# Down-projection low-rank product: 128-column stationary operand, both hidden parts in one matmul, separate sum of the two halves

A Trainium2 kernel in raw Bass, reviewed for correctness before it was run.

## The reference

~~~python
import numpy as np
import jax
import jax.numpy as jnp
def _softmax(x, axis=-1):
    return jax.nn.softmax(x, axis=axis)
def _gelu(x):
    return jax.nn.gelu(x, approximate=True)
def _silu(x):
    return jax.nn.silu(x)
def _sigmoid(x):
    return jax.nn.sigmoid(x)
def _layernorm(x, axis=-1, eps=1e-05):
    m = jnp.mean(x, axis=axis, keepdims=True)
    v = jnp.var(x, axis=axis, keepdims=True)
    return (x - m) / jnp.sqrt(v + eps)
def _scatter_add(tgt, idx, src, axis=0):
    return tgt.at[idx].add(src)
def _segment_sum(src, seg, n):
    return jax.ops.segment_sum(src, seg, n)
kernel_name = 'mk_cond_resid_d4_seqx_r2_e8302c'
def setup_inputs(seed: int=0):
    np.random.seed(seed)
    _w = jnp.asarray
    def _rec_inputs():
        import jax
        import jax.numpy as jnp
        _rk = jax.random.key(seed)
        x = -0.000125 + 0.9999 * jax.random.normal(jax.random.fold_in(_rk, 1), (64, 128, 512), jnp.float32)
        _lenS = 128 - jax.random.randint(jax.random.fold_in(_rk, 7), (64,), 0, max(1, 128 // 4) + 1, jnp.int32)
        _lenS2 = 128 - jax.random.randint(jax.random.fold_in(_rk, 8), (64,), 0, max(1, 128 // 4) + 1, jnp.int32)
        fside_Bx2_0 = -2.90419 + 8.51931 * jax.random.normal(jax.random.fold_in(_rk, 11), (64, 2), jnp.float32)
        condB_angle = 0.0111926 + 0.196324 * jax.random.normal(jax.random.fold_in(_rk, 12), (64,), jnp.float32)
        itok_B_0_7 = jax.random.randint(jax.random.fold_in(_rk, 13), (64,), 0, 8, jnp.int32)
        itok_B_0_2 = jax.random.randint(jax.random.fold_in(_rk, 14), (64,), 0, 3, jnp.int32)
        itok_B_0_8 = jax.random.randint(jax.random.fold_in(_rk, 15), (64,), 0, 9, jnp.int32)
        return (x, fside_Bx2_0, condB_angle, itok_B_0_7, itok_B_0_2, itok_B_0_8)
    x, fside_Bx2_0, condB_angle, itok_B_0_7, itok_B_0_2, itok_B_0_8 = _rec_inputs()
    def _L0_cond_setup():
        import jax, jax.numpy as jnp
        import numpy as np
        B, H, W = (32, 512, 512)
        SCALE_DX = 1.0
        SCALE_ANGLE = 1.0
        def _rigid_transform(X, dx, angle):
            b, h, w = X.shape
            gx = jnp.arange(w, dtype=jnp.float32)[None, :] - w / 2.0
            gy = jnp.arange(h, dtype=jnp.float32)[:, None] - h / 2.0
            theta = angle * SCALE_ANGLE
            c = jnp.cos(theta)[:, None, None]
            s = jnp.sin(theta)[:, None, None]
            xp = c * gx - s * gy + dx[:, 0, None, None] * SCALE_DX
            yp = s * gx + c * gy + dx[:, 1, None, None] * SCALE_DX
            gx_n = yp / h * 2.0
            gy_n = xp / w * 2.0
            ix = (gx_n + 1.0) * 0.5 * (w - 1)
            iy = (gy_n + 1.0) * 0.5 * (h - 1)
            ix0 = jnp.floor(ix)
            iy0 = jnp.floor(iy)
            wx1 = ix - ix0
            wy1 = iy - iy0
            wx0 = 1.0 - wx1
            wy0 = 1.0 - wy1
            ix0i = ix0.astype(jnp.int32)
            iy0i = iy0.astype(jnp.int32)
            ix1i = ix0i + 1
            iy1i = iy0i + 1
            bidx = jnp.arange(b, dtype=jnp.int32)[:, None, None]
            def gather(yi, xi):
                valid = (xi >= 0) & (xi <= w - 1) & (yi >= 0) & (yi <= h - 1)
                xc = jnp.clip(xi, 0, w - 1)
                yc = jnp.clip(yi, 0, h - 1)
                return X[bidx, yc, xc] * valid.astype(X.dtype)
            out = gather(iy0i, ix0i) * (wy0 * wx0) + gather(iy0i, ix1i) * (wy0 * wx1) + gather(iy1i, ix0i) * (wy1 * wx0) + gather(iy1i, ix1i) * (wy1 * wx1)
            return out
        key = jax.random.key(seed)
        k1, k2, k3 = jax.random.split(key, 3)
        X = jax.random.normal(k1, (B, H, W), dtype=jnp.float32)
        dx = jax.random.normal(k2, (B, 2), dtype=jnp.float32) * 8.0
        angle = jax.random.normal(k3, (B,), dtype=jnp.float32) * 0.2
        return {'X': X, 'dx': dx, 'angle': angle}
    _L0_cond_all = _L0_cond_setup()
    _L0_cond_in = {k: v for k, v in _L0_cond_all.items() if k in ()}
    del _L0_cond_all
    def _L1_cond_setup():
        import jax, jax.numpy as jnp
        import numpy as np
        B, S, D, F = (32, 256, 512, 2048)
        R_COMMON, R_DOMAIN, E = (16, 16, 8)
        ALPHA = 2.0
        def _expert_lora(x, expert_ids, Wa, Wb):
            Ab = Wa[expert_ids]
            Bb = Wb[expert_ids]
            low = jnp.einsum('bsd,brd->bsr', x, Ab)
            return ALPHA * jnp.einsum('bsr,bor->bso', low, Bb)
        key = jax.random.key(seed)
        ks = jax.random.split(key, 12)
        sd = lambda k, shape: jax.random.normal(k, shape, dtype=jnp.float32) * (1.0 / np.sqrt(shape[-1]))
        return {'hidden_states': jax.random.normal(ks[0], (B, S, D), dtype=jnp.float32), 'expert_ids': jax.random.randint(ks[1], (B,), 0, E, dtype=jnp.int32), 'wi': sd(ks[2], (F, D)), 'wo': sd(ks[3], (D, F)), 'common_wi_a': sd(ks[4], (R_COMMON, D)), 'common_wi_b': sd(ks[5], (F, R_COMMON)), 'common_wo_a': sd(ks[6], (R_COMMON, F)), 'common_wo_b': sd(ks[7], (D, R_COMMON)), 'experts_wi_a': sd(ks[8], (E, R_DOMAIN, D)), 'experts_wi_b': sd(ks[9], (F, R_DOMAIN)) * jnp.ones((E, 1, 1)) * 0.0 + sd(ks[9], (E, F, R_DOMAIN)), 'experts_wo_a': sd(ks[10], (E, R_DOMAIN, F)), 'experts_wo_b': sd(ks[11], (E, D, R_DOMAIN))}
    _L1_cond_all = _L1_cond_setup()
    _L1_cond_in = {k: v for k, v in _L1_cond_all.items() if k in ('wi', 'wo', 'common_wi_a', 'common_wi_b', 'common_wo_a', 'common_wo_b', 'experts_wi_a', 'experts_wi_b', 'experts_wo_a', 'experts_wo_b')}
    del _L1_cond_all
    def _L2_cond_setup():
        import jax, jax.numpy as jnp
        import numpy as np
        NEG_INF = -1e+30
        key = jax.random.key(seed)
        k1, k2, k3, k4, k5 = jax.random.split(key, 5)
        B, S, D, A = (16, 512, 512, 128)
        hidden = jax.random.normal(k1, (B, S, D), dtype=jnp.float32)
        W1 = jax.random.normal(k2, (D, A), dtype=jnp.float32) / np.sqrt(D)
        b1 = jax.random.normal(k3, (A,), dtype=jnp.float32) * 0.01
        v = jax.random.normal(k4, (A,), dtype=jnp.float32) / np.sqrt(A)
        prompt_type_ids = jax.random.randint(k5, (B,), 0, 3, dtype=jnp.int32)
        return {'hidden': hidden, 'W1': W1, 'b1': b1, 'v': v, 'prompt_type_ids': prompt_type_ids}
    _L2_cond_all = _L2_cond_setup()
    _L2_cond_in = {k: v for k, v in _L2_cond_all.items() if k in ('W1', 'b1', 'v')}
    del _L2_cond_all
    def _L3_cond_setup():
        import jax, jax.numpy as jnp
        import numpy as np
        LN_EPS = 1e-05
        key = jax.random.key(seed)
        ks = jax.random.split(key, 8)
        B, S, H, A, L = (32, 1024, 512, 128, 10)
        return {'hidden_states': jax.random.normal(ks[0], (B, S, H), dtype=jnp.float32), 'language_ids': jax.random.randint(ks[1], (B,), 0, L, dtype=jnp.int64), 'W1': jax.random.normal(ks[2], (L, H, A), dtype=jnp.float32) * (1.0 / np.sqrt(H)), 'b1': jnp.zeros((L, A), dtype=jnp.float32), 'W2': jax.random.normal(ks[3], (L, A, H), dtype=jnp.float32) * (1.0 / np.sqrt(A)), 'b2': jnp.zeros((L, H), dtype=jnp.float32), 'gamma': jnp.ones((L, H), dtype=jnp.float32), 'beta': jnp.zeros((L, H), dtype=jnp.float32)}
    _L3_cond_all = _L3_cond_setup()
    _L3_cond_in = {k: v for k, v in _L3_cond_all.items() if k in ('W1', 'b1', 'W2', 'b2', 'gamma', 'beta')}
    del _L3_cond_all
    return {'x': x, 'fside_Bx2_0': fside_Bx2_0, 'condB_angle': condB_angle, 'itok_B_0_7': itok_B_0_7, 'itok_B_0_2': itok_B_0_2, 'itok_B_0_8': itok_B_0_8, 'L1_cond_wi': _L1_cond_in['wi'], 'L1_cond_wo': _L1_cond_in['wo'], 'L1_cond_common_wi_a': _L1_cond_in['common_wi_a'], 'L1_cond_common_wi_b': _L1_cond_in['common_wi_b'], 'L1_cond_common_wo_a': _L1_cond_in['common_wo_a'], 'L1_cond_common_wo_b': _L1_cond_in['common_wo_b'], 'L1_cond_experts_wi_a': _L1_cond_in['experts_wi_a'], 'L1_cond_experts_wi_b': _L1_cond_in['experts_wi_b'], 'L1_cond_experts_wo_a': _L1_cond_in['experts_wo_a'], 'L1_cond_experts_wo_b': _L1_cond_in['experts_wo_b'], 'L2_cond_W1': _L2_cond_in['W1'], 'L2_cond_b1': _L2_cond_in['b1'], 'L2_cond_v': _L2_cond_in['v'], 'L3_cond_W1': _L3_cond_in['W1'], 'L3_cond_b1': _L3_cond_in['b1'], 'L3_cond_W2': _L3_cond_in['W2'], 'L3_cond_b2': _L3_cond_in['b2'], 'L3_cond_gamma': _L3_cond_in['gamma'], 'L3_cond_beta': _L3_cond_in['beta']}
def reference(x, fside_Bx2_0, condB_angle, itok_B_0_7, itok_B_0_2, itok_B_0_8, L1_cond_wi, L1_cond_wo, L1_cond_common_wi_a, L1_cond_common_wi_b, L1_cond_common_wo_a, L1_cond_common_wo_b, L1_cond_experts_wi_a, L1_cond_experts_wi_b, L1_cond_experts_wo_a, L1_cond_experts_wo_b, L2_cond_W1, L2_cond_b1, L2_cond_v, L3_cond_W1, L3_cond_b1, L3_cond_W2, L3_cond_b2, L3_cond_gamma, L3_cond_beta):
    import jax
    import jax.numpy as jnp
    def _L0_cond_ref(X, dx, angle):
        import jax, jax.numpy as jnp
        import numpy as np
        B, H, W = (32, 512, 512)
        SCALE_DX = 1.0
        SCALE_ANGLE = 1.0
        def _rigid_transform(X, dx, angle):
            b, h, w = X.shape
            gx = jnp.arange(w, dtype=jnp.float32)[None, :] - w / 2.0
            gy = jnp.arange(h, dtype=jnp.float32)[:, None] - h / 2.0
            theta = angle * SCALE_ANGLE
            c = jnp.cos(theta)[:, None, None]
            s = jnp.sin(theta)[:, None, None]
            xp = c * gx - s * gy + dx[:, 0, None, None] * SCALE_DX
            yp = s * gx + c * gy + dx[:, 1, None, None] * SCALE_DX
            gx_n = yp / h * 2.0
            gy_n = xp / w * 2.0
            ix = (gx_n + 1.0) * 0.5 * (w - 1)
            iy = (gy_n + 1.0) * 0.5 * (h - 1)
            ix0 = jnp.floor(ix)
            iy0 = jnp.floor(iy)
            wx1 = ix - ix0
            wy1 = iy - iy0
            wx0 = 1.0 - wx1
            wy0 = 1.0 - wy1
            ix0i = ix0.astype(jnp.int32)
            iy0i = iy0.astype(jnp.int32)
            ix1i = ix0i + 1
            iy1i = iy0i + 1
            bidx = jnp.arange(b, dtype=jnp.int32)[:, None, None]
            def gather(yi, xi):
                valid = (xi >= 0) & (xi <= w - 1) & (yi >= 0) & (yi <= h - 1)
                xc = jnp.clip(xi, 0, w - 1)
                yc = jnp.clip(yi, 0, h - 1)
                return X[bidx, yc, xc] * valid.astype(X.dtype)
            out = gather(iy0i, ix0i) * (wy0 * wx0) + gather(iy0i, ix1i) * (wy0 * wx1) + gather(iy1i, ix0i) * (wy1 * wx0) + gather(iy1i, ix1i) * (wy1 * wx1)
            return out
        return _rigid_transform(X, dx, angle)
    def _L1_cond_ref(hidden_states, expert_ids, wi, wo, common_wi_a, common_wi_b, common_wo_a, common_wo_b, experts_wi_a, experts_wi_b, experts_wo_a, experts_wo_b):
        import jax, jax.numpy as jnp
        import numpy as np
        B, S, D, F = (32, 256, 512, 2048)
        R_COMMON, R_DOMAIN, E = (16, 16, 8)
        ALPHA = 2.0
        def _expert_lora(x, expert_ids, Wa, Wb):
            Ab = Wa[expert_ids]
            Bb = Wb[expert_ids]
            low = jnp.einsum('bsd,brd->bsr', x, Ab)
            return ALPHA * jnp.einsum('bsr,bor->bso', low, Bb)
        x = hidden_states
        hidden_i = jnp.einsum('bsd,fd->bsf', x, wi)
        hidden_i += ALPHA * jnp.einsum('bsr,fr->bsf', jnp.einsum('bsd,rd->bsr', x, common_wi_a), common_wi_b)
        hidden_i += _expert_lora(x, expert_ids, experts_wi_a, experts_wi_b)
        hidden_i = jax.nn.relu(hidden_i)
        hidden_o = jnp.einsum('bsf,df->bsd', hidden_i, wo)
        hidden_o += ALPHA * jnp.einsum('bsr,dr->bsd', jnp.einsum('bsf,rf->bsr', hidden_i, common_wo_a), common_wo_b)
        hidden_o += _expert_lora(hidden_i, expert_ids, experts_wo_a, experts_wo_b)
        return hidden_o
    def _L2_cond_ref(hidden, W1, b1, v, prompt_type_ids):
        import jax, jax.numpy as jnp
        import numpy as np
        NEG_INF = -1e+30
        B, S, D = hidden.shape
        attn_in = jnp.tanh(jnp.einsum('bsd,da->bsa', hidden, W1) + b1)
        scores = jnp.einsum('bsa,a->bs', attn_in, v)
        idx = jnp.arange(S)
        j = idx[:, None]
        l = idx[None, :]
        prefix_m = l <= j
        postfix_m = l >= j
        cloze_m = l != j
        pt = prompt_type_ids[:, None, None]
        mask = jnp.where(pt == 0, prefix_m[None], jnp.where(pt == 1, postfix_m[None], cloze_m[None]))
        masked_scores = jnp.where(mask, scores[:, None, :], NEG_INF)
        p = jax.nn.softmax(masked_scores, axis=-1)
        cnt = jnp.sum(mask, axis=-1).astype(hidden.dtype)
        pooled = jnp.einsum('bjl,bld->bjd', p, hidden) / cnt[..., None]
        return pooled
    def _L3_cond_ref(hidden_states, language_ids, W1, b1, W2, b2, gamma, beta):
        import jax, jax.numpy as jnp
        import numpy as np
        LN_EPS = 1e-05
        w1 = W1[language_ids]
        w2 = W2[language_ids]
        h = jnp.einsum('bsh,bha->bsa', hidden_states, w1) + b1[language_ids][:, None, :]
        h = jax.nn.relu(h)
        adapted = jnp.einsum('bsa,bah->bsh', h, w2) + b2[language_ids][:, None, :]
        x = hidden_states + adapted
        mean = jnp.mean(x, axis=-1, keepdims=True)
        var = jnp.mean(jnp.square(x - mean), axis=-1, keepdims=True)
        normed = (x - mean) * jax.lax.rsqrt(var + LN_EPS)
        return normed * gamma[language_ids][:, None, :] + beta[language_ids][:, None, :]
    x = x + _L0_cond_ref(x, fside_Bx2_0, condB_angle)
    x = x + _L1_cond_ref(x, itok_B_0_7, L1_cond_wi, L1_cond_wo, L1_cond_common_wi_a, L1_cond_common_wi_b, L1_cond_common_wo_a, L1_cond_common_wo_b, L1_cond_experts_wi_a, L1_cond_experts_wi_b, L1_cond_experts_wo_a, L1_cond_experts_wo_b)
    x = x + _L2_cond_ref(x, L2_cond_W1, L2_cond_b1, L2_cond_v, itok_B_0_2)
    x = x + _L3_cond_ref(x, itok_B_0_8, L3_cond_W1, L3_cond_b1, L3_cond_W2, L3_cond_b2, L3_cond_gamma, L3_cond_beta)
    return x
_drawn_inputs = setup_inputs
def setup_inputs(seed=0):
    import zlib
    import numpy as np
    out = dict(_drawn_inputs(seed))
    spreads = {'L3_cond_b1': (0.0, 2.0),
     'L3_cond_b2': (0.0, 2.0),
     'L3_cond_gamma': (1.0, 0.6),
     'L3_cond_beta': (0.0, 0.666)}
    factors = {'L2_cond_W1': 4.469, 'L2_cond_b1': 64.0, 'L2_cond_v': 3.937}
    for name, (base, spread) in spreads.items():
        noise = np.random.default_rng([zlib.crc32(name.encode()), seed]).standard_normal(out[name].shape)
        drawn = base * np.exp(spread * noise) if base else spread * noise
        out[name] = jnp.asarray(drawn.astype(out[name].dtype))
    for name, factor in factors.items():
        out[name] = (out[name] * factor).astype(out[name].dtype)
    return out
~~~

## The kernel before

This version passed the check below.

Parts that the change does not touch are left out, as marked.

~~~python
import numpy as np
import concourse.bass as bass
from concourse import mybir
from contextlib import ExitStack
T = 128
D = 512
F = 2048
KT = D // 128
FT = F // 128
E, R = 8, 16
NL = 10
A = 128
ALPHA = 2.0
EPS = 1e-5
BIG = 1e30
ACT_UP = 16.0
W_UP = 64.0
PS_DOWN = 1.0 / (ACT_UP * W_UP)
RING = 8
LAG = 6
PARTS = ((0, 0), (0, 1), (1, 0))
RY = (T - 1) / D
RX = (D - 1) / T
GP = 8
NG = 8
Q = GP * GP
HALF = Q // 2
LOADED = 32
TAPS = 3
SW, SS = 76, 32
LEFT = 2 * SS
NS = (D + LEFT) // SS + 1
PADY = 5
ROWS = 144
SLOT = NS * ROWS * SW
SLOTS = 4
RUN = 4 * SW + 44
OFF_MAX = 2 * SW + 39
NT = 3 * NG
XLO, XHI = -float(LEFT), float(D)
YLO, YHI = -float(PADY), float(T)
ALU = mybir.AluOpType
ACT = mybir.ActivationFunctionType
fp32, i32, f16, bf16 = mybir.dt.float32, mybir.dt.int32, mybir.dt.float16, mybir.dt.bfloat16
def build(nc, x, fside, angle, tok_expert, tok_prompt, tok_lang, wi, wo, cwi_a, cwi_b, cwo_a, cwo_b,
          ewi_a, ewi_b, ewo_a, ewo_b, aW1, ab1, av, lW1, lb1, lW2, lb2, lgamma, lbeta, out):
    B = x.shape[0]
    NP = B // 2
    ctx = ExitStack()
    with ctx:
        def sb(name, shape, dt=fp32):
            return ctx.enter_context(nc.sbuf_tensor(name, shape, dt))
        def sem(name):
            return ctx.enter_context(nc.semaphore(name))
        def ap(handle, offset, dims):
            return bass.AP(handle.tensor, offset, dims)
        strips = nc.dram_tensor("strips", (SLOTS, NS, ROWS, SW), fp32).ap()
        ia_dram = nc.dram_tensor("ia_dram", (E, 128, KT * 4 * R), f16).ap()
        ib_dram = nc.dram_tensor("ib_dram", (E, 2, 2, R, F), f16).ap()
        oa_dram = nc.dram_tensor("oa_dram", (E, 128, FT * 2 * R), f16).ap()
        ob_dram = nc.dram_tensor("ob_dram", (E, 4, R, 2 * D), f16).ap()
        frac_dram = nc.dram_tensor("frac_dram", (B, 2 * Q), fp32).ap()
        offs_dram = nc.dram_tensor("offs_dram", (B, Q), i32).ap()
        mask_dram = nc.dram_tensor("mask_dram", (3, T, T), fp32).ap()
        group_dram = nc.dram_tensor("group_dram", (128, B, NT), fp32).ap()
        wiT = sb("wiT", [128, 2, KT, F], f16)
        woT = sb("woT", [128, 2, FT, D], f16)
        N_IA, N_OA = KT * 4 * R, FT * 2 * R
        experts = sb("experts", [128, E * (N_IA + N_OA) + 2 * F + 2 * D], f16)
        cuts_all = np.cumsum([0, E * N_IA, 2 * F, E * N_OA, 2 * D]).tolist()
        ia_all, ib_all, oa_all, ob_all = (experts[:, a:b] for a, b in zip(cuts_all[:-1], cuts_all[1:]))
        cuts_now = np.cumsum([0, 2 * N_IA, F, 2 * N_OA, 2 * D]).tolist()
        ia_now, ib_now, oa_now, ob_now = (experts[:, a:b] for a, b in zip(cuts_now[:-1], cuts_now[1:]))
        ewiaT = ia_now.rearrange("p (k t s c) -> p k t s c", k=2, t=KT, s=2)
        ewibT = ib_now
        ewoaT = oa_now.rearrange("p (k t c) -> p k t c", k=2, t=FT)
        ewobT = ob_now.rearrange("p (s d) -> p s d", s=2)
        aw1 = sb("aw1", [128, KT, A])
        ab1c = sb("ab1c", [A, 1])
        avc = sb("avc", [A, 1])
        vneg = sb("vneg", [A, T])
        lb2_parts = sb("lb2_parts", [96, D], bf16)
        ident = sb("ident", [128, 128])
        prompt_mask = sb("prompt_mask", [T, 3, T])
        is_prefix = sb("is_prefix", [128, B])
        is_postfix = sb("is_postfix", [128, B])
        inv_count = sb("inv_count", [128, B])
        lb1_img = sb("lb1_img", [A, B])
        lang_hot = sb("lang_hot", [128, B])
        lang_row = sb("lang_row", [1, B], i32)
        expert_row = sb("expert_row", [1, B], i32)
        prompt_row = sb("prompt_row", [1, B], i32)
        N_WIN, N_PROD, N_TAPS = 2 * NG * RUN, TAPS * TAPS * D // 2, 2 * TAPS * D
# ... lines 94 to 99 left out
        group_now = sb("group_now", [128, SLOTS, NT])
        frac_pix = sb("frac_pix", [128, SLOTS, 2 * Q])
        offs = sb("offs", [1, SLOTS, Q], i32)
        offs_now = sb("offs_now", [1, Q], i32)
        gather_now = sb("gather_now", [128, 2, NG], i32)
        no_offset = sb("no_offset", [128, NG], i32)
        group_all = work[:, 0:B * NT].rearrange("p (b c) -> p b c", c=NT)
        frac_all = group_all[:, :, 0:2 * NG].rearrange("p b (x g) -> p b x g", x=2)
        gather_all = group_all[:, :, 2 * NG:NT].bitcast(i32)
        xs = sb("xs", [T, 2, 2, D])
        x1T = sb("x1T", [128, 2, KT, 2 * T], f16)
        hidden = sb("hidden", [128, 4, 2 * T])
        hidden_parts = sb("hidden_parts", [128, 2, RING, 2 * T], f16)
        low_i = sb("low_i", [128, 2 * T], f16)
        low_o = sb("low_o", [128, 2 * T], f16)
        x2 = sb("x2", [T, 2, 2, D])
        xT = sb("xT", [128, 2, KT, T])
        att = sb("att", [A, 2, T])
        masked = sb("masked", [T, 2, T])
        probs = sb("probs", [T, 2, T])
        probsT = sb("probsT", [T, 2, T])
        hA = att
        neg_max = sb("neg_max", [T, 2])
        row_sum = sb("row_sum", [T, 2])
        pool_scale = sb("pool_scale", [T, 2])
        stats = sb("stats", [T, 2, 6])
        mv = sb("mv", [T, 2, 2])
        rstd = sb("rstd", [T, 2])
        lb1_now = sb("lb1_now", [A, 2])
        lang_now = sb("lang_now", [96, 2, T], bf16)
        var_eps = sb("var_eps", [T, 2])
# ... lines 131 to 138 left out
        NA = B + 1
        ang = sb("ang", [128, NA])
        sincos = sb("sincos", [128, 2, NA])
        trig = sb("trig", [128, 2, NA])
        part_i = sb("part_i", [128, 2], i32)
        part = sb("part", [128, 4])
        pixel_i = warp_sum[:, 0:2 * Q].bitcast(i32).rearrange("p (a q) -> p a q", a=2)
        group_i = warp_sum[:, 2 * Q:2 * Q + 2 * NG].bitcast(i32).rearrange("p (a g) -> p a g", a=2)
        group = warp_sum[:, 2 * Q + 2 * NG:2 * Q + 4 * NG].rearrange("p (a g) -> p a g", a=2)
        shift = masked[:, 0, :].rearrange("p (b c) -> p b c", c=2)[:, 0:B, :]
        ids_i, ids = (t[:, :, :].rearrange("p k t -> p (k t)")[:, 0:2 * B].rearrange("p (n b) -> p n b", n=2)
                      for t in (probs, probsT))
        ids_i = ids_i.bitcast(i32)
        banks = [ctx.enter_context(nc.psum_tensor(f"bank{n}", [128, 512], fp32)) for n in range(8)]
        up_ps = [banks[0], banks[1]]
        down_ps = [banks[2], banks[3]]
        low_ps = banks[4]
        tr_ps = banks[5]
        mid_ps = banks[6]
        wide_ps = banks[7]
        in_loaded = sem("in_loaded")
        wi_in = [sem("wi_in0"), sem("wi_in1")]
        wo_in = [sem("wo_in0"), sem("wo_in1")]
        common_in = sem("common_in")
        corr_in = sem("corr_in")
        ewib_in = sem("ewib_in")
        zero_ready = sem("zero_ready")
        strips_zero = sem("strips_zero")
        consts_ready = sem("consts_ready")
        pool_chain = sem("pool_chain")
        set_chain = sem("set_chain")
        set_ready = sem("set_ready")
        sin_ready = sem("sin_ready")
# ... lines 172 to 188 left out
        taps_used = sem("taps_used")
        win_used = sem("win_used")
        x1_ready = sem("x1_ready")
        x1T_ps = sem("x1T_ps")
        x1T_hi = sem("x1T_hi")
        x1T_ready = sem("x1T_ready")
        low_i_ps = sem("low_i_ps")
        low_i_hi = sem("low_i_hi")
        low_i_ready = sem("low_i_ready")
        up_done = sem("up_done")
        hidden_hi = sem("hidden_hi")
        hidden_ready = sem("hidden_ready")
        down_done = sem("down_done")
        low_o_ps = sem("low_o_ps")
        low_o_hi = sem("low_o_hi")
        low_o_ready = sem("low_o_ready")
        ffn_done = sem("ffn_done")
        x2_ready = sem("x2_ready")
        x2T_ps = sem("x2T_ps")
        xT_ready = sem("xT_ready")
        att_ps = sem("att_ps")
        att_ready = sem("att_ready")
        score_ps = sem("score_ps")
        masked_ready = sem("masked_ready")
        probs_ready = sem("probs_ready")
        probsT_ps = sem("probsT_ps")
        probsT_ready = sem("probsT_ready")
        pooled_ps = sem("pooled_ps")
        x3_ready = sem("x3_ready")
        x3T_ps = sem("x3T_ps")
        h_ps = sem("h_ps")
# ... lines 220 to 232 left out
        expert_ob_in = sem("expert_ob_in")
        def ge(eng, s, n):
            if not isinstance(n, int) or n > 0:
                eng.wait_ge(s, n)
        def there(i, first):
            return not isinstance(i, int) or first <= i < NP + first
        room = woT[:, :, :, :].rearrange("p s t d -> p (s t d)").bitcast(fp32)
        st_ewib = room[:, 0:2048].rearrange("p (t e r) -> p t e r", e=E, r=R)
# ... lines 241 to 245 left out
        x2_flat = x2[:, :, :, :].rearrange("p q k d -> p (q k d)")
        parts_flat = hidden_parts[:, :, :, :].rearrange("p s r t -> p (s r t)").bitcast(fp32)
        st_wi = [room[:, 6144:8192], x2_flat]
        st_wo = [parts_flat, x2_flat]
# ... lines 250 to 261 left out
        def load_wo(eng, r):
            eng.dma_start(st_wo[r % 2], wo[r * 128:(r + 1) * 128, :]).then_inc(wo_in[r % 2], 16)
        jobs = ([("cwib", t) for t in range(FT // 4)] + [("cwob", 0)] + [("wi", t) for t in range(FT)]
                + [("ewia", 0), ("lb1", 0)] + [("ewoa", t) for t in range(4)] + [("ewob", 0)]
                + [("ewib", t) for t in range(4)]
# ... lines 267 to 295 left out
        CORR = 2 + KT + 4
# ... lines 297 to 301 left out
        def _(sp):
# ... lines 303 to 380 left out
            def load_expert_oa(a):
                picks = [pick_expert(a * 2 + k) for k in range(2)]
                ge(sp, down_done, a * FT)
                for k, pick in enumerate(picks):
                    sp.dma_start(ewoaT[:, k].rearrange("p t c -> p (t c)"), oa_dram[pick].squeeze(0)).then_inc(expert_oa_in, 16)
            def load_expert_ob(a):
                picks = [pick_expert(a * 2 + k) for k in range(2)]
# ... lines 388 to 455 left out
        def _(pool):
# ... lines 457 to 462 left out
            g.memset(low_i[:, :], 0.0).then_inc(consts_ready, 1)
            g.memset(low_o[:, :], 0.0).then_inc(consts_ready, 1)
            g.memset(no_offset[:, :], 0).then_inc(pool_chain, 1)
            g.iota(part_i[:, 0:1], pattern=[[0, 1]], base=0, channel_multiplier=1).then_inc(consts_ready, 1)
# ... lines 467 to 480 left out
            def gather(a, k, par):
# ... lines 482 to 489 left out
                for gi in range(NG):
                    at = gather_now[:, k, gi:gi + 1]
                    g.indirect_dma_start(out=win[:, k, gi, :], out_offset=None, in_=flat,
                                         in_offset=bass.IndirectOffsetOnAxis(at, 0)).then_inc(gathered[k], 16)
            def deviations(c):
                count = [0]
# ... lines 496 to 531 left out
        def _(dve):
# ... lines 533 to 556 left out
            PI = 3.1415925
# ... lines 558 to 606 left out
            M = B * NG
# ... lines 608 to 687 left out
            def body(i, q, first=True, second=True):
                c, w = i - 1, i + 1
                ffn, tail, warp = there(i, 0), there(i, 1), there(i, -1)
                count = [0]
                def link(ins):
# ... lines 693 to 699 left out
                def load_offsets(h, part):
                    n = LOADED // 2
                    first = h * HALF + part * n
                    v.load(regs[part * n:(part + 1) * n], offs_now[0:1, first:first + n])
                def products(k, h, start, end, w=w):
                    n = w * 2 + k
                    if h == 0 and start == 0:
                        dve.wait_ge(gathered[k], w * (16 * NG) + 16 * NG)
                    for m in range(start, end):
                        j, row = m // GP, m % GP
                        if m == 0:
                            dve.wait_ge(taps_ready, n * 2 + (h + 1))
                        at = v.snap(regs[m], min_val=0, max_val=OFF_MAX)
                        first = win[:, k, :, bass.ds(at, 1)]
                        seen = bass.AP(first.tensor, first.offset, [first.ap[0], [RUN, NG], [SW, TAPS], [1, TAPS]])
                        wx = tap[:, 1, :, h * (GP // 2) + j, :, row].rearrange("p t g -> p g t")
                        last = v.tensor_tensor(prods[:, :, :, j, :, row].rearrange("p a b g -> p g b a"), seen,
                                               wx.unsqueeze(2).broadcast_to([128, NG, TAPS, TAPS]), ALU.mult)
                    if end == HALF and h == 1:
                        last.then_inc(win_used, 1)
                        dve.wait_ge(win_used, n + 1)
                    elif end == HALF:
                        link(last)
                def sums(k, h, then=None):
# ... lines 724 to 744 left out
                    dve.wait_ge(x_in[k], w * 16 + 16)
                    x1 = xs[:, 1 - q, k, :]
                    v.tensor_tensor(x1, x1, warped, ALU.add).then_inc(x1_ready, 1)
                    dve.wait_ge(x1_ready, w * 2 + (k + 1))
                def residual(k):
                    dve.wait_ge(ffn_done, c * 2 + (k + 1))
                    v.scalar_tensor_tensor(x2[:, 1 - q, k, :], down_ps[k][:, :], PS_DOWN, xs[:, 1 - q, k, :],
                                           ALU.mult, ALU.add).then_inc(x2_ready, 1)
                def low_part(out, ps, high_ready, ready):
                    for k in range(2):
                        cols = slice(k * T, (k + 1) * T)
                        high, low = (out[k * 64 + n * 32:k * 64 + (n + 1) * 32, cols] for n in range(2))
                        dve.wait_ge(high_ready, i * 2 + (k + 1))
                        v.scalar_tensor_tensor(low, ps[k * 64:k * 64 + 32, cols], ALPHA / W_UP, high,
                                               ALU.mult, ALU.subtract).then_inc(ready, 1)
                def hidden_low(g):
                    if not ffn:
                        evacuate_low(4 if g < 7 else len(jobs))
                    else:
                        f = 2 * g
                        dve.wait_ge(hidden_hi, i * FT + (f + 2))
                        v.tensor_tensor(hidden_parts[:, 1, f % RING:f % RING + 2, :], hidden[:, f % 4:f % 4 + 2, :],
                                        hidden_parts[:, 0, f % RING:f % RING + 2, :], ALU.subtract).then_inc(hidden_ready, 1)
                def x1T_low(k):
                    dve.wait_ge(x1T_hi, w * 2 + (k + 1))
                    cols = slice(k * T, (k + 1) * T)
                    v.scalar_tensor_tensor(x1T[:, 1, :, cols], up_ps[k][:, :].rearrange("p (t c) -> p t c", t=KT), ACT_UP,
                                           x1T[:, 0, :, cols], ALU.mult, ALU.subtract).then_inc(x1T_ready, 1)
                def mask_scores(k):
                    n = c * 2 + k
                    now = masked[:, k, :]
                    dve.wait_ge(mask_in[k], c * 16 + 16)
                    dve.wait_ge(score_ps, n + 1)
                    link(v.memset(neg_max[:, k:k + 1], 0.0))
                    v.tensor_tensor_reduce(out=now, in0=mid_ps[:, 0:T], in1=now, scale=1.0, scalar=3e38,
                                           op0=ALU.add, op1=ALU.min, accum_out=neg_max[:, k:k + 1]).then_inc(masked_ready, 1)
                def add_pooled(k):
                    n = c * 2 + k
                    ps, x3 = pool_scale[:, k:k + 1], x2[:, 1 - q, k, :]
                    if k == 0:
                        dve.wait_ge(probs_ready, n + 2)
                        link(v.reciprocal(pool_scale[:, :], row_sum[:, :]))
                        link(v.tensor_tensor(pool_scale[:, :], pool_scale[:, :], inv_count[:, bass.ds(n, 2)], ALU.mult))
                    dve.wait_ge(pooled_ps, n + 1)
                    v.scalar_tensor_tensor(x3, wide_ps[:, :], ps, x3, ALU.mult, ALU.add).then_inc(x3_ready, 1)
                def adapted(k):
                    n = c * 2 + k
                    yk = y[:, k, :]
                    dve.wait_ge(adapt_ps, n + 1)
                    ge(dve, stored[k], c * 16)
                    v.tensor_tensor(yk, wide_ps[:, :], x2[:, 1 - q, k, :], ALU.add).then_inc(adapt_read, 1)
                def statistics(b, k):
# ... lines 797 to 812 left out
                dve.sem_clear(dve_chain)
                ahead = there(i, -2)
                if first:
                    if isinstance(i, int) and i == -1:
                        take_offsets(0)
                        dve.wait_ge(dve_chain, count[0])
                        for part in range(2):
                            load_offsets(0, part)
                        products(0, 0, 0, 16)
                    if warp:
                        products(0, 0, 16, 24)
                    if ffn:
                        low_part(low_i, mid_ps, low_i_hi, low_i_ready)
                    if there(i, 2):
                        statistics(i - 2, 1)
# ... lines 828 to 832 left out
                    if warp:
                        products(0, 0, 24, HALF)
                    hidden_low(0)
                    if warp:
# ... lines 837 to 846 left out
                if warp:
                    products(0, 1, 0, 8)
                hidden_low(2)
                if warp:
                    products(0, 1, 8, HALF)
                    take_offsets(1)
                    sums(0, 1, 0)
# ... lines 854 to 860 left out
                if warp:
                    products(1, 0, 0, HALF // 2)
                hidden_low(4)
                if warp:
                    products(1, 0, HALF // 2, HALF)
                    sums(1, 0, 1)
                hidden_low(5)
                if warp:
                    products(1, 1, 0, 24)
                hidden_low(6)
                if warp:
                    products(1, 1, 24, HALF)
                if tail:
                    adapted(0)
                if warp:
                    if ahead:
                        take_offsets(0, w + 1, q)
                    sums(1, 1, 0 if ahead else None)
                    add_warp(1)
                hidden_low(7)
                if warp:
                    x1T_low(0)
                if tail:
                    adapted(1)
                if warp:
                    x1T_low(1)
                if tail:
                    statistics(c, 0)
                if ahead:
                    products(0, 0, 0, 16, w + 1)
                if ffn:
                    low_part(low_o, low_ps, low_o_hi, low_o_ready)
            for i in range(-1, 3):
                body(i, i % 2)
            body(3, 1, second=False)
            with dve.Fori(2, NP // 2 - 1) as i:
                body(i * 2 - 1, 1, first=False)
                body(i * 2, 0)
                body(i * 2 + 1, 1, second=False)
            body(NP - 3, 1, first=False)
            for i in range(NP - 2, NP + 2):
                body(i, i % 2)
        @block.scalar
        def _(act):
            s = nc.scalar
            act.wait_ge(set_ready, 2)
            s.activation(sincos[:, :, :], trig[:, :, :], ACT.Sin).then_inc(sin_ready, 1)
            tap_rows = taps.rearrange("p (x t m) -> p x t m", x=2, t=TAPS)
            def hat(a, k, h):
                n = a * 2 + k
                before, mid, after = (tap_rows[:, :, t, h * D // 2:(h + 1) * D // 2] for t in range(TAPS))
                act.wait_ge(tap_sums, n * 4 + (h * 2 + 2))
                s.activation(mid, before, ACT.Abs).then_inc(hat_mid, 1)
                s.activation(after, before, ACT.Relu)
                act.wait_ge(hat_mid, n * 2 + (h + 1))
                s.activation(mid, mid, ACT.Identity, scale=-1.0, bias=one[:, 0:1])
                s.activation(before, before, ACT.Relu, scale=-1.0).then_inc(taps_ready, 1)
            hats_after = {15: [(0, 0, 0), (0, 0, 1)], 27: [(0, 1, 0)], 35: [(0, 1, 1)], splits[-1]: [(1, 0, 0)]}
            for n, job in enumerate(jobs):
                dst, src, factor = job_ends(*job)
                act.wait_ge(pe_set, n + 1)
                for high in dst[0] if job[0] == "ewia" else [dst[0]]:
                    last = s.activation(high, src, ACT.Copy, scale=factor)
                last.then_inc(ev_act, 1)
                if job[0] not in plain:
                    for of in hats_after.get(splits[n + 1], ()):
                        hat(*of)
                if job in (("wi", 3), ("wi", 7)):
                    load_wi(act, 2 + job[1] // 4)
                elif job == ("wi", 8):
                    act.wait_ge(strips_zero, 16 * -(-per // 2048))
                    load_wo(act, 0)
                elif job == ("wi", 15):
                    load_wo(act, 1)
                elif job in (("wo", (0, 3)), ("wo", (1, 3))):
                    load_wo(act, 2 + job[1][0])
            act.wait_ge(corr_in, 16 * CORR)
            def body(i, q):
                c, w = i - 1, i + 1
                ffn, tail, warp = there(i, 0), there(i, 1), there(i, -1)
                def copy_T(k, filled):
                    act.wait_ge(filled, c * 2 + (k + 1))
                    s.activation(xT[:, k, :, :].rearrange("p t c -> p (t c)"), tr_ps[:, :], ACT.Copy).then_inc(xT_ready, 1)
                def attend(k):
                    act.wait_ge(att_ps, c * 2 + (k + 1))
                    s.activation(att[:, k, :], mid_ps[:, 0:T], ACT.Tanh, bias=ab1c[:, 0:1]).then_inc(att_ready, 1)
                def exponentials(k):
                    act.wait_ge(masked_ready, c * 2 + (k + 1))
                    s.activation(probs[:, k, :], masked[:, k, :], ACT.Exp, bias=neg_max[:, k:k + 1], scale=-1.0,
                                 accum_out=row_sum[:, k:k + 1]).then_inc(probs_ready, 1)
                def copy_probs(k):
                    act.wait_ge(probsT_ps, c * 2 + (k + 1))
                    s.activation(probsT[:, k, :], mid_ps[:, 0:T], ACT.Copy).then_inc(probsT_ready, 1)
                def adapter_relu(k):
                    act.wait_ge(h_ps, c * 2 + (k + 1))
                    s.activation(hA[:, k, :], mid_ps[:, 0:T], ACT.Relu, bias=lb1_now[:, k:k + 1]).then_inc(h_ready, 1)
                steps = {2: [(copy_T, 0, x2T_ps)], 3: [(copy_T, 1, x2T_ps), (attend, 0)], 4: [(attend, 1)],
                         6: [(exponentials, 0)], 7: [(exponentials, 1)], 8: [(copy_probs, 0)], 9: [(copy_probs, 1)],
                         11: [(copy_T, 0, x3T_ps)], 12: [(copy_T, 1, x3T_ps)],
                         13: [(adapter_relu, 0)], 14: [(adapter_relu, 1)]}
                act.sem_clear(act_chain)
                ge(act, h_ready, c * 2)
                ge(act, adapt_ps, c * 2)
                if tail:
                    s.activation(lb1_now[:, :], lb1_img[:, bass.ds(c * 2, 2)], ACT.Copy).then_inc(act_chain, 1)
                    s.activation(lang_now[:, :, :], lang_hot[0:96, bass.ds(c * 2, 2)].unsqueeze(2).broadcast_to([96, 2, T]),
                                 ACT.Copy).then_inc(lang_ready, 1)
                    act.wait_ge(act_chain, 1)
                def project(out, ps, filled, ready):
                    act.wait_ge(filled, i + 1)
                    for k in range(2):
                        rows, cols = slice(k * 64, k * 64 + 32), slice(k * T, (k + 1) * T)
                        s.activation(out[rows, cols], ps[rows, cols], ACT.Copy, scale=ALPHA / W_UP).then_inc(ready, 1)
                if ffn:
                    project(low_i, mid_ps, low_i_ps, low_i_hi)
                hats = {}
                if warp and not (isinstance(i, int) and i == -1):
                    hats = {5: (i + 1, 0, 1), 8: (i + 1, 1, 0), 11: (i + 1, 1, 1)}
                    if there(i, -2):
                        hats[15] = (i + 2, 0, 0)
                for f in range(FT):
                    if ffn:
                        act.wait_ge(up_done, i * FT + (f + 1))
                        ge(act, hidden_ready, i * (FT // 2) + (f // 2 - 1))
                        s.activation(hidden[:, f % 4, :], up_ps[f % 2][:, 0:2 * T], ACT.Relu, scale=1.0 / W_UP)
                        ge(act, down_done, i * FT + (f - RING + 1))
                        s.activation(hidden_parts[:, 0, f % RING, :], up_ps[f % 2][:, 0:2 * T], ACT.Relu,
                                     scale=1.0 / W_UP).then_inc(hidden_hi, 1)
                    if tail:
                        for step in steps.get(f, []):
                            step[0](*step[1:])
                    if f in hats:
                        hat(*hats[f])
                if warp:
                    for k in range(2):
                        act.wait_ge(x1T_ps, w * 2 + (k + 1))
                        s.activation(x1T[:, 0, :, k * T:(k + 1) * T], up_ps[k][:, :].rearrange("p (t c) -> p t c", t=KT),
                                     ACT.Copy, scale=ACT_UP).then_inc(x1T_hi, 1)
                if ffn:
                    project(low_o, low_ps, low_o_ps, low_o_hi)
            for i in range(-1, 4):
                body(i, i % 2)
            with act.Fori(1, NP // 4 - 1) as i:
                for n in range(4):
                    body(i * 4 + n, n % 2)
            for i in range(NP - 4, NP + 2):
                body(i, i % 2)
        @block.tensor
        def _(pe):
            t = nc.tensor
            def transposes(dst, src, width=128):
                for n in range(4):
                    last = t.transpose(dst[:, n * 128:(n + 1) * 128], src(n), ident[:, :])
                return last
            def tile(n):
                return slice(n * 128, (n + 1) * 128)
            def images(k):
                return slice(k * T, (k + 1) * T)
            pe.wait_ge(consts_ready, 12)
            pe.wait_ge(common_in, 16 * 7)
            for n, (kind, j) in enumerate(jobs):
# ... lines 1022 to 1030 left out
                elif kind == "wi":
# ... lines 1032 to 1035 left out
                    for m in range(KT):
                        at = (j % 4) * D + m * 128
                        t.matmul(b[:, tile(m)], st_wi[j // 4 % 2][:, at:at + 128], ident[:, :], is_transpose=True, start=True, stop=False)
                        last = t.matmul(b[:, tile(m)], st_cwia[:, tile(m)], cwibT[j // 4][:, tile(j % 4)], start=False, stop=True)
                elif kind == "ewia":
# ... lines 1041 to 1049 left out
                elif kind == "ewib":
                    if j == 0:
                        pe.wait_ge(ewib_in, 16 * FT)
                    last = transposes(b, lambda m: st_ewib[:, 4 * j + m].rearrange("p e r -> p (e r)"))
                else:
# ... lines 1055 to 1057 left out
                    for m in range(4):
                        at = (4 * j + m) * 128
                        t.matmul(b[:, tile(m)], st_wo[dt % 2][:, at:at + 128], ident[:, :], is_transpose=True, start=True, stop=False)
                        last = t.matmul(b[:, tile(m)], st_cwoa[j][:, tile(m)], cwobT[:, tile(dt)], start=False, stop=True)
                last.then_inc(pe_set, 1)
            pe.wait_ge(ev_dve, splits[-1])
            pe.wait_ge(set_ready, 4)
            def body(i, q):
                c, w = i - 1, i + 1
                ffn, tail, warp = there(i, 0), there(i, 1), there(i, -1)
                def x2_T(k):
                    n = c * 2 + k
                    pe.wait_ge(x2_ready, n + 1)
                    ge(pe, xT_ready, c * 4 + k)
                    transposes(tr_ps, lambda m: x2[:, 1 - q, k, tile(m)]).then_inc(x2T_ps, 1)
                def att_in(k):
# ... lines 1074 to 1096 left out
                def pooled(k):
# ... lines 1098 to 1101 left out
                    else:
                        ge(pe, adapt_read, n)
                    t.matmul(wide_ps[:, :], probsT[:, k, :], x2[:, 1 - q, k, :], start=True, stop=True).then_inc(pooled_ps, 1)
                def x3_T(k):
# ... lines 1106 to 1133 left out
                def up_main(f):
                    b = up_ps[f % 2]
                    if f >= 2:
                        pe.wait_ge(hidden_hi, i * FT + (f - 1))
                    for m in range(KT):
                        for ws, xs_ in PARTS:
                            t.matmul(b[:, 0:2 * T], wiT[:, ws, m, tile(f)], x1T[:, xs_, m, :],
                                     start=(m == 0 and ws + xs_ == 0), stop=False)
                def up_low(f):
                    if f == 0:
                        pe.wait_ge(low_i_ready, i * 2 + 2)
                    t.matmul(up_ps[f % 2][:, 0:2 * T], ewibT[:, tile(f)], low_i[:, :], start=False, stop=True).then_inc(up_done, 1)
                def down_low():
                    for k in range(2):
                        pe.wait_ge(low_o_ready, c * 2 + (k + 1))
                        if k == 0:
                            pe.wait_ge(expert_ob_in, c * 32 + 32)
                        for ws in range(2):
                            last = t.matmul(down_ps[k][:, :], low_o[:, images(k)], ewobT[:, ws, :],
                                            start=False, stop=(ws == 1))
                        last.then_inc(ffn_done, 1)
                def down(f):
                    pe.wait_ge(hidden_ready, i * (FT // 2) + (f // 2 + 1))
                    if f == 0:
                        ge(pe, x2_ready, i * 2)
                        pe.wait_ge(expert_oa_in, i * 32 + 32)
                    first, end = (f == 0), (f == FT - 1)
                    for k in range(2):
                        for hs in range(2):
                            low = t.matmul(low_ps[k * 64:k * 64 + 2 * R, images(k)], ewoaT[:, k, f, :], hidden_parts[:, hs, f % RING, k * T:(k + 1) * T],
                                           start=(first and hs == 0), stop=(end and hs == 1))
                    if end:
                        low.then_inc(low_o_ps, 1)
                    for k in range(2):
                        for n, (hs, ws) in enumerate(PARTS):
                            last = t.matmul(down_ps[k][:, :], hidden_parts[:, hs, f % RING, k * T:(k + 1) * T], woT[:, ws, f, :],
                                            start=(first and n == 0), stop=False)
                    last.then_inc(down_done, 1)
                if ffn:
                    pe.wait_ge(x1T_ready, i * 2 + 2)
                    pe.wait_ge(expert_i_in, i * 64 + 64)
                    ge(pe, h_ready, c * 2)
                    for k in range(2):
                        for m in range(KT):
                            for n, (ws, xs_) in enumerate(PARTS):
                                last = t.matmul(mid_ps[k * 64:k * 64 + 2 * R, images(k)], ewiaT[:, k, m, ws, :], x1T[:, xs_, m, k * T:(k + 1) * T],
                                                start=(m + n == 0), stop=(m == KT - 1 and n == 2))
                    last.then_inc(low_i_ps, 1)
                    for f in range(2):
                        up_main(f)
                    up_low(0)
                if tail:
                    down_low()
                if ffn:
                    up_low(1)
                for f in range(2, FT):
                    if ffn:
                        up_main(f)
                        up_low(f)
# ... lines 1193 to 1197 left out
                def x1_T(k):
                    ge(pe, hidden_hi, w * FT)
                    pe.wait_ge(x1_ready, w * 2 + (k + 1))
                    transposes(up_ps[k], lambda m: xs[:, 1 - q, k, tile(m)]).then_inc(x1T_ps, 1)
                if ffn:
                    for f in range(FT - LAG, FT - LAG + 2):
                        down(f)
                if warp:
                    x1_T(0)
                if tail:
                    adapter_out(1)
                if ffn:
                    down(FT - LAG + 2)
                if warp:
                    x1_T(1)
                if ffn:
                    for f in range(FT - LAG + 3, FT):
                        down(f)
            for i in range(-1, 4):
# ... lines 1217 to 1222 left out
_INS = ['x', 'fside_Bx2_0', 'condB_angle', 'itok_B_0_7', 'itok_B_0_2', 'itok_B_0_8', 'L1_cond_wi', 'L1_cond_wo',
# ... lines 1224 to 1227 left out
def kernel(**inputs):
# ... lines 1229 to 1232 left out
    for name in _INS:
        a = np.ascontiguousarray(inputs[name])
        arrays[f"in_{name}_dram"] = a
        args.append(nc.dram_tensor(f"in_{name}_dram", a.shape, mybir.dt.from_np(a.dtype), kind="ExternalInput").ap())
    shape = inputs["x"].shape
    out = nc.dram_tensor("out_0_dram", tuple(shape), fp32, kind="ExternalOutput").ap()
# ... lines 1239 to 1241 left out
~~~

## The change

The low-rank part of the down projection used four matmuls per F-tile with 32-column weights. The change issues one matmul per image. It takes a 128-column weight slice, whose first 32 columns are the wanted ones, and streams the high and low hidden parts together as 256 columns. The two halves land in separate columns of the bank. ScalarE copies the high half into the new `low_sum`, VectorE adds the low half, and the existing high/low split of `low_o` then reads `low_sum`.

~~~diff
--- before.py
+++ after.py
@@ -68,13 +68,13 @@
         N_IA, N_OA = KT * 4 * R, FT * 2 * R
         experts = sb("experts", [128, E * (N_IA + N_OA) + 2 * F + 2 * D], f16)
         cuts_all = np.cumsum([0, E * N_IA, 2 * F, E * N_OA, 2 * D]).tolist()
         ia_all, ib_all, oa_all, ob_all = (experts[:, a:b] for a, b in zip(cuts_all[:-1], cuts_all[1:]))
-        cuts_now = np.cumsum([0, 2 * N_IA, F, 2 * N_OA, 2 * D]).tolist()
+        cuts_now = np.cumsum([0, 2 * N_IA, F, 2 * N_OA + 96, 2 * D]).tolist()
         ia_now, ib_now, oa_now, ob_now = (experts[:, a:b] for a, b in zip(cuts_now[:-1], cuts_now[1:]))
         ewiaT = ia_now.rearrange("p (k t s c) -> p k t s c", k=2, t=KT, s=2)
         ewibT = ib_now
-        ewoaT = oa_now.rearrange("p (k t c) -> p k t c", k=2, t=FT)
+        ewoaT = oa_now[:, 0:2 * N_OA].rearrange("p (k t c) -> p k t c", k=2, t=FT)
         ewobT = ob_now.rearrange("p (s d) -> p s d", s=2)
         aw1 = sb("aw1", [128, KT, A])
         ab1c = sb("ab1c", [A, 1])
         avc = sb("avc", [A, 1])
@@ -111,8 +111,9 @@
         hidden = sb("hidden", [128, 4, 2 * T])
         hidden_parts = sb("hidden_parts", [128, 2, RING, 2 * T], f16)
         low_i = sb("low_i", [128, 2 * T], f16)
         low_o = sb("low_o", [128, 2 * T], f16)
+        low_sum = sb("low_sum", [128, 2 * T])
         x2 = sb("x2", [T, 2, 2, D])
         xT = sb("xT", [128, 2, KT, T])
         att = sb("att", [A, 2, T])
         masked = sb("masked", [T, 2, T])
@@ -152,8 +153,9 @@
         banks = [ctx.enter_context(nc.psum_tensor(f"bank{n}", [128, 512], fp32)) for n in range(8)]
         up_ps = [banks[0], banks[1]]
         down_ps = [banks[2], banks[3]]
         low_ps = banks[4]
+        low_by = low_ps[:, :].rearrange("p (k s t) -> p k s t", k=2, s=2)
         tr_ps = banks[5]
         mid_ps = banks[6]
         wide_ps = banks[7]
         in_loaded = sem("in_loaded")
@@ -200,8 +202,10 @@
         hidden_ready = sem("hidden_ready")
         down_done = sem("down_done")
         low_o_ps = sem("low_o_ps")
         low_o_hi = sem("low_o_hi")
+        low_copy = sem("low_copy")
+        low_sum_ready = sem("low_sum_ready")
         low_o_ready = sem("low_o_ready")
         ffn_done = sem("ffn_done")
         x2_ready = sem("x2_ready")
         x2T_ps = sem("x2T_ps")
@@ -756,8 +760,13 @@
                         high, low = (out[k * 64 + n * 32:k * 64 + (n + 1) * 32, cols] for n in range(2))
                         dve.wait_ge(high_ready, i * 2 + (k + 1))
                         v.scalar_tensor_tensor(low, ps[k * 64:k * 64 + 32, cols], ALPHA / W_UP, high,
                                                ALU.mult, ALU.subtract).then_inc(ready, 1)
+                def sum_low():
+                    for k in range(2):
+                        dve.wait_ge(low_copy, i * 2 + (k + 1))
+                        now = low_sum[k * 64:k * 64 + 32, k * T:(k + 1) * T]
+                        v.tensor_tensor(now, now, low_by[0:32, k, 1], ALU.add).then_inc(low_sum_ready, 1)
                 def hidden_low(g):
                     if not ffn:
                         evacuate_low(4 if g < 7 else len(jobs))
                     else:
@@ -886,11 +895,15 @@
                     x1T_low(1)
                 if tail:
                     statistics(c, 0)
                 if ahead:
-                    products(0, 0, 0, 16, w + 1)
+                    products(0, 0, 0, 10, w + 1)
                 if ffn:
-                    low_part(low_o, low_ps, low_o_hi, low_o_ready)
+                    sum_low()
+                if ahead:
+                    products(0, 0, 10, 16, w + 1)
+                if ffn:
+                    low_part(low_o, low_sum, low_o_hi, low_o_ready)
             for i in range(-1, 3):
                 body(i, i % 2)
             body(3, 1, second=False)
             with dve.Fori(2, NP // 2 - 1) as i:
@@ -965,11 +978,11 @@
                     s.activation(lb1_now[:, :], lb1_img[:, bass.ds(c * 2, 2)], ACT.Copy).then_inc(act_chain, 1)
                     s.activation(lang_now[:, :, :], lang_hot[0:96, bass.ds(c * 2, 2)].unsqueeze(2).broadcast_to([96, 2, T]),
                                  ACT.Copy).then_inc(lang_ready, 1)
                     act.wait_ge(act_chain, 1)
-                def project(out, ps, filled, ready):
-                    act.wait_ge(filled, i + 1)
+                def project(out, ps, filled, ready, per=1):
                     for k in range(2):
+                        act.wait_ge(filled, i * per + (1 + k * (per - 1)))
                         rows, cols = slice(k * 64, k * 64 + 32), slice(k * T, (k + 1) * T)
                         s.activation(out[rows, cols], ps[rows, cols], ACT.Copy, scale=ALPHA / W_UP).then_inc(ready, 1)
                 if ffn:
                     project(low_i, mid_ps, low_i_ps, low_i_hi)
@@ -996,9 +1009,12 @@
                         act.wait_ge(x1T_ps, w * 2 + (k + 1))
                         s.activation(x1T[:, 0, :, k * T:(k + 1) * T], up_ps[k][:, :].rearrange("p (t c) -> p t c", t=KT),
                                      ACT.Copy, scale=ACT_UP).then_inc(x1T_hi, 1)
                 if ffn:
-                    project(low_o, low_ps, low_o_ps, low_o_hi)
+                    act.wait_ge(low_o_ps, i + 1)
+                    for k in range(2):
+                        s.activation(low_sum[k * 64:k * 64 + 32, k * T:(k + 1) * T], low_by[0:32, k, 0], ACT.Copy).then_inc(low_copy, 1)
+                    project(low_o, low_sum, low_sum_ready, low_o_hi, 2)
             for i in range(-1, 4):
                 body(i, i % 2)
             with act.Fori(1, NP // 4 - 1) as i:
                 for n in range(4):
@@ -1155,14 +1171,15 @@
                 def down(f):
                     pe.wait_ge(hidden_ready, i * (FT // 2) + (f // 2 + 1))
                     if f == 0:
                         ge(pe, x2_ready, i * 2)
+                        ge(pe, low_sum_ready, i * 2)
                         pe.wait_ge(expert_oa_in, i * 32 + 32)
                     first, end = (f == 0), (f == FT - 1)
                     for k in range(2):
-                        for hs in range(2):
-                            low = t.matmul(low_ps[k * 64:k * 64 + 2 * R, images(k)], ewoaT[:, k, f, :], hidden_parts[:, hs, f % RING, k * T:(k + 1) * T],
-                                           start=(first and hs == 0), stop=(end and hs == 1))
+                        at = (k * FT + f) * 2 * R
+                        low = t.matmul(low_by[:, k], oa_now[:, at:at + 128], hidden_parts[:, :, f % RING, k * T:(k + 1) * T],
+                                       start=(first and k == 0), stop=(end and k == 1))
                     if end:
                         low.then_inc(low_o_ps, 1)
                     for k in range(2):
                         for n, (hs, ws) in enumerate(PARTS):
~~~

## The check

The check is the build for the chip, then a run in the instruction-level simulator with its race detector on. The run must end, and the outputs must be finite and agree with the reference within bounds. The ways it can end:

A. it passes
B. a data race: two accesses to the same memory (SBUF, PSUM or DRAM) that nothing orders, a PSUM bank conflict among them
C. a semaphore race: a wait that different increments can meet, or an increment or clear that is not ordered with a wait and can change what the wait sees
D. deadlock or hang: instructions wait on each other for ever, whether the build finds the cycle, the simulator stops, or the run times out
E. NaN or inf turns up in an output or on the way
F. wrong values: finite, but they differ from the reference by more than the check allows
G. a read of memory that was never written or still holds another tile's data, or an access out of bounds
H. the build refuses the kernel: no space, an operand or instruction that the hardware rules do not allow, or a check of the builder such as low-precision accumulation
I. the chip stops the program with an error

## The review, before the run

**Weight slice bounds.** `at = (k * FT + f) * 2 * R` peaks at 31*32 = 992, so the slice ends at 1120. `oa_now` is now 2*512 + 96 = 1120 wide, so it fits exactly.
- In `experts` the cuts become 0, 512, 2560, 3680, 4704. The pad is columns 3584–3680, inside `ib_all` (2048–6144), which setup fills, so its contents should be finite stale weights.
- `ob_now` moves clear of the pad and stays inside `ib_all`, so the setup ordering that covered it before still does.
- The extra columns only feed output rows 32–127, which nobody reads.

**Weight reload.** For k=0 the slice runs into image 1's weights. Both loads are covered by `pe.wait_ge(expert_oa_in, i * 32 + 32)`. The next load waits `down_done` at `a * FT`, after all these matmuls.

**PSUM written-bits.** Both images share bank 4 and all quadrants. `start=(first and k == 0)` clears the bits of the whole bank. Image 1's first matmul finds its bits clear and overwrites, then accumulates. One start and one stop per bank is the right form.

**Reuse of bank 4.** `down(0)` waits `low_sum_ready` at `i * 2`, and also `x2_ready`. Both follow every read of the previous pair.

**Counts.**
- `low_copy` gets 2 per pair; DVE waits `i * 2 + (k + 1)`.
- `low_sum_ready` gets 2 per pair; `project` with `per=2` waits `2i+1` and `2i+2`.
- With `per=1` both waits are `i+1`, as before.
- ACT→DVE→ACT→DVE forms no cycle.

**`low_sum`.**
- The DVE read in `low_part` follows the DVE write through `low_sum_ready` → `project` → `low_o_hi`.
- The next pair's overwrite waits on `low_o_ps`, which comes after `down_low` waited on `low_o_ready`.
- The two images use disjoint rows and columns.
- It costs 1 KiB per partition. The visible tensors come to roughly 195 KiB or less, so space looks sufficient.

**Operand rules.** `sum_low` has one SBUF and one PSUM input, so their differing start quadrants are legal. `low_part` now has two SBUF inputs, both starting at `k * 64`. Moving data from quadrant 0 to quadrant 2 is a shift of the kind `low_part` already made.

**Split of `products`.** 0–10 then 10–16 keeps the same registers. The gather and tap waits fire in the first call.

**Least trusted place: concurrent readers of bank 4.** Formerly image 0 sat on partitions 0–31 and image 1 on 64–95. ACT could read image 1 while DVE read image 0, in different quadrants. Now both images are read from `low_by[0:32, ...]`, quadrant 0 of one bank.

ACT issues copy k=0, increments `low_copy`, then issues copy k=1 with no wait between. DVE needs only `low_copy >= 2i+1` before it reads `low_by[0:32, 0, 1]`. So ACT's read of `low_by[0:32, 1, 0]` (columns 256–383) and DVE's read of columns 128–255 are unordered. They fall in the same bank and the same 32 partitions.

The Trainium skill's page "PSUM — Partial Sum Buffer" says any two different engines on one bank and quadrant collide, two reads and disjoint columns included. The ten `products` ahead of the sum may often delay DVE past the second copy, but that is timing, not order.

The other shared PSUM reads shown keep to this rule. `x1T_low` reads a different bank from ACT's next copy, and `low_part(low_i, mid_ps, ...)` uses quadrants 0 and 2. Waiting for both copies (`i * 2 + 2`) before the first sum would close the gap.

**Numerics.** Adding the high and low products after PSUM rather than inside it changes only fp32 rounding.

Chances: A 0.22, B 0.66, C 0.01, D 0.02, E 0.01, F 0.03, G 0.02, H 0.03, I 0.00.

Forecast: B

## The result

The version failed with a data race.

~~~text
PsumBankConflict: PSUM bank conflict (core 0): DVE READ(bank4) and the earlier Activation READ(bank4) both use PSUM bank 4, partitions 0-31, and nothing orders them: the earlier instruction is Activation instruction #132 and engine DVE is only synchronized with Activation instructions through #131. Two engines may not access one 2048-byte PSUM bank within the same 32-partition quadrant at the same time, reads included and whether or not their bytes overlap (here partitions 0-31 on Activation and 0-31 on DVE): the bank is one single-ported RAM per partition and the hardware does not arbitrate. On trn2 the NEFF runs to completion and NRT reports TRAINIUM_NC_ERROR_TYPE_PSUM_COLLISION (NRT_EXEC_COMPLETED_WITH_ERR, code 1004), a colliding read can return corrupted data and a colliding Activation or DVE write is mostly dropped; measured for every pairing of a PE write, an Activation read or write and a DVE read or write in one block, clean across quadrants and across banks. Order the two with a semaphore wait, or put them on different banks. (neuron-cc's scheduler fences such pairs, in a pass concourse does not run; Tile serializes the accesses to each PSUM bank.)
Prior Instruction I-14721 : ACT Activation out=[dt.float32@low_sum_set+16512:[[256, 32], [1, 128]]] in=[dt.float32@bank4_set+256:[[512, 32], [1, 128]], 0, 1, 0] func=ActivationFunctionType.Copy  update:S[low_copy]++1
Current Instruction I-7072 : DVE TensorTensor wait:S[low_copy]>=1 out=[dt.float32@low_sum_set:[[256, 32], [1, 128]]] in=[dt.float32@low_sum_set:[[256, 32], [1, 128]], dt.float32@bank4_set+128:[[512, 32], [1, 128]]] op=AluOpType.add  update:S[low_sum_ready]++1
~~~

## The repair

A later version passed the same check. Against the failing version:

~~~diff
--- before.py
+++ after.py
@@ -757,19 +757,19 @@
                 def low_part(out, ps, high_ready, ready):
                     for k in range(2):
                         cols = slice(k * T, (k + 1) * T)
                         high, low = (out[k * 64 + n * 32:k * 64 + (n + 1) * 32, cols] for n in range(2))
                         dve.wait_ge(high_ready, i * 2 + (k + 1))
                         v.scalar_tensor_tensor(low, ps[k * 64:k * 64 + 32, cols], ALPHA / W_UP, high,
                                                ALU.mult, ALU.subtract).then_inc(ready, 1)
                 def sum_low():
                     for k in range(2):
-                        dve.wait_ge(low_copy, i * 2 + (k + 1))
+                        dve.wait_ge(low_copy, i * 2 + 2)
                         now = low_sum[k * 64:k * 64 + 32, k * T:(k + 1) * T]
                         v.tensor_tensor(now, now, low_by[0:32, k, 1], ALU.add).then_inc(low_sum_ready, 1)
                 def hidden_low(g):
                     if not ffn:
                         evacuate_low(4 if g < 7 else len(jobs))
                     else:
                         f = 2 * g
                         dve.wait_ge(hidden_hi, i * FT + (f + 2))
                         v.tensor_tensor(hidden_parts[:, 1, f % RING:f % RING + 2, :], hidden[:, f % 4:f % 4 + 2, :],
~~~

## Why

**The fault.** ScalarE and VectorE read the same PSUM bank, in the same 32 partitions, with nothing ordering one pair of those reads. The new ScalarE code issues two copies in a row, with no wait between them:

`s.activation(low_sum[k * 64:k * 64 + 32, k * T:(k + 1) * T], low_by[0:32, k, 0], ACT.Copy).then_inc(low_copy, 1)`

VectorE's `sum_low` waits with `dve.wait_ge(low_copy, i * 2 + (k + 1))` and then reads `low_by[0:32, k, 1]`. For k=0 that wait is met by the first copy alone. The second copy, which reads `low_by[0:32, 1, 0]`, may still be running or not yet started.

**Layout.** `low_by` views the 512 columns of bank 4 as k=2, s=2, t=128. The four pieces therefore start at columns 0, 128, 256 and 384, and all are read from partitions 0-31. Distinct columns do not help. A conflict is judged by bank and 32-partition quadrant, reads against reads included.

**The message, decoded.**
- The earlier access is an Activation reading `bank4_set+256`, which is k=1, s=0. It writes `low_sum_set+16512`, and 16512 = 64*256 + 128, which is row 64, column 128. It is the second copy.
- The later access is a DVE TensorTensor reading `bank4_set+128`, which is k=0, s=1. It writes `low_sum_set` at offset 0, so it is the first sum.
- Its wait is `S[low_copy]>=1`. With `i * 2 + (k + 1) = 1`, this is i=0, k=0, the first pair.
- "DVE is only synchronized with Activation instructions through #131" fits the first copy being #131 and the second #132, since the two are adjacent in code.

**Why the older form was safe.** Before the change, the products of the two images stood at `low_ps[k * 64:k * 64 + 2 * R, images(k)]`. Image 0 used partitions 0-31 and image 1 used 64-95. ScalarE could read image 1 while VectorE read image 0, because they were in different quadrants. The per-image handshake depended on that separation. The change kept the per-image wait and moved both images into quadrant 0.

**The repair.** One line changes: `dve.wait_ge(low_copy, i * 2 + 2)`. For k=1 the value is the same as before. For k=0 it now requires both copies of the pair to have completed. The increments sit on the copies themselves, so both bank 4 reads by ScalarE are over when VectorE starts.

This is a cure, because it adds the missing order. It closes no cycle: the second copy follows the first with no wait between them, and neither waits for the `sum_low` of the same pair; the wait placed directly before them is `low_o_ps` at `i + 1`.

The next pair was already ordered. The copies of pair i+1 need `low_o_ps`, which follows `down(0)`, and that waits `ge(pe, low_sum_ready, i * 2)`. After the copies, `project` reads `low_sum` in SBUF and not bank 4, so no further ScalarE read of the bank falls beside the second sum.

**What is not at fault.** The wider `oa_now`, the 128-column stationary slice, the single `start` per bank, the `per=2` waits, `low_sum` and the split of `products` all stand unchanged in the version that passed.

**Not settled.** The report states that nothing orders the two reads. It does not show whether they overlapped in simulated time, or what values a real overlap would have given. Giving the images different banks or quadrants would also separate them (not run).

## On a chip

The fault can do harm on a chip if the two reads overlap: the Trainium skill's page "PSUM — Partial Sum Buffer" reports that a ScalarE read against a VectorE read of one bank and quadrant raised `PSUM_COLLISION` in every run of its test, with wrong data mostly returned to the readers and the run ending in status 1004. Whether this kernel's two reads would overlap in time on a chip is not shown: no chip run is printed, and where `ahead` holds the `products` call before the sum may delay VectorE.

## The review in hindsight

The review was right on both the letter and the place. The deciding step was to compare partitions before and after: "Formerly image 0 sat on partitions 0–31 and image 1 on 64–95", and now both are read from `low_by[0:32, ...]`. It then asked what the k=0 wait covers, and found that `low_copy >= 2i+1` leaves the second copy unordered.

The pair it named, columns 256–383 by ScalarE against columns 128–255 by VectorE, is the pair in the tool's message. The fix it proposed, waiting for `i * 2 + 2` before the first sum, is the line of the repair. It also refused to count the ten `products` as an order, calling that "timing, not order".

One small flaw lies elsewhere: "roughly 195 KiB or less" is given with no sum, and some allocations are left out of the listing, so space was not closed by that figure. The run getting past the build shows that space sufficed.

## What to carry to other kernels

When a change moves results to other PSUM partitions or columns, list again every pair of engines that reads or writes each bank × 32-partition quadrant. Reads count, and disjoint columns do not separate them. A per-item handshake that was safe while the items lay in different quadrants can leave a pair unordered once they share one. For each wait, ask which of the other engine's accesses to that quadrant it covers, and do not count slow work in between as an order.
